# A change to a kernel

A Trainium2 kernel in Tile for eight cores. Each change is traced through the code before it is run; then its result is given, and at the end why.

## The inputs

From the reference program:

~~~python
kernel_name = 'mk_perceiver_d1_seqx_r4_faea43'
~~~

The reference program's inputs, by name, type and shape, before any split over the cores:

~~~text
x: bfloat16 [8, 64, 256]
ctx_1024: bfloat16 [8, 1601, 256]
L0_xattn_ln_gamma: bfloat16 [256]
L0_xattn_ln_beta: bfloat16 [256]
L0_xattn_w_q: bfloat16 [256, 1024]
L0_xattn_w_kv: bfloat16 [256, 2048]
L0_xattn_w_out: bfloat16 [1024, 256]
L0_xattn_b_out: bfloat16 [256]
L0_xattn_gate: bfloat16 [1]
L0_attn_Wq: bfloat16 [256, 512]
L0_attn_Wk: bfloat16 [256, 512]
L0_attn_Wv: bfloat16 [256, 512]
L0_attn_Wo: bfloat16 [512, 256]
L0_attn_bo: bfloat16 [256]
L0_ffn_W_router: bfloat16 [256, 8]
L0_ffn_b_router: bfloat16 [8]
L0_ffn_W1: bfloat16 [8, 256, 1024]
L0_ffn_b1: bfloat16 [8, 1024]
L0_ffn_W2: bfloat16 [8, 1024, 256]
L0_ffn_b2: bfloat16 [8, 256]
~~~

## The kernel

This version passes the check below.

~~~python
import numpy as np
from concourse import mybir
from concourse import masks
F32 = mybir.dt.float32
BF = mybir.dt.bfloat16
HF = mybir.dt.float16
AF = mybir.ActivationFunctionType
ALU = mybir.AluOpType
EPS = 1e-5
NWARM = 7
OB_SCALE = 1.0 / 512
LN_K = 2.0 ** -60
SUM_S = (15.6, 1e6)
SUM_A = (1e-15, 1e15)
LOG_V = 16.5
def input_shard_spec():
    b = (("core_a", "core_b", "hbm"), None, None)
    return {"x": b, "ctx_1024": b}
def kernel(tc, ins, outs):
    nc = tc.nc
    out = outs[0]
    ET = mybir.EngineType
    pe, dve, act, pool, sp = nc.tensor, nc.vector, nc.scalar, nc.gpsimd, nc.sync
    NT = 64
    KT = 13
    KK = [128] * 12 + [65]
    with (
        tc.sbuf_pool(name="w", bufs=1) as W,
        tc.sbuf_pool(name="pt", bufs=4) as PT,
        tc.psum_pool(name="ps", bufs=1) as PS,
        tc.manual_schedule(engines={ET.PE, ET.DVE, ET.Activation, ET.Pool, ET.SP}),
    ):
        def wt(shape, dt, name):
            return W.tile(shape, dt, name=name)
        n_ps = [0]
        def ps(shape, dt, tag, bufs):
            n_ps[0] += 1
            return PS.tile(shape, dt, tag=tag, bufs=bufs, name=f"{tag}{n_ps[0]}")
        def psm(shape, dt=F32):
            return ps(shape, dt, "m", 2)
        def pss(shape, dt=F32):
            return ps(shape, dt, "s", 3)
        x_sb = wt([NT, 256], BF, "x_sb")
        sp.dma_start(out=x_sb[:], in_=ins["x"][0])
        gb4 = wt([4, 128], BF, "gb4")
        sp.dma_start(out=gb4[0:2, :], in_=ins["L0_xattn_ln_gamma"].rearrange("(t p) -> t p", p=128))
        pool.dma_start(out=gb4[2:4, :], in_=ins["L0_xattn_ln_beta"].rearrange("(t p) -> t p", p=128))
        wq = wt([128, 2, 1024], BF, "wq")
        wkv = wt([128, 2, 2048], BF, "wkv")
        wq_d = ins["L0_xattn_w_q"].rearrange("(t p) c -> p t c", p=128)
        wkv_d = ins["L0_xattn_w_kv"].rearrange("(t p) c -> p t c", p=128)
        ctx = wt([128, KT, 256], BF, "ctx")
        ctx_d = ins["ctx_1024"][0]
        ctx_main = ctx_d[0:1536, :].rearrange("(p k) d -> p k d", k=12)
        sp.dma_start(out=wkv[:, :, 0:512], in_=wkv_d[:, :, 0:512])
        sp.dma_start(out=wq[:, :, 0:512], in_=wq_d[:, :, 0:512])
        sp.dma_start(out=ctx[:, 0:4, :], in_=ctx_main[:, 0:4, :])
        sp.dma_start(out=ctx[:, 4:8, :], in_=ctx_main[:, 4:8, :])
        sp.dma_start(out=ctx[:, 8:12, :], in_=ctx_main[:, 8:12, :])
        sp.dma_start(out=ctx[0:65, 12, :], in_=ctx_d[1536:1601, :])
        sp.dma_start(out=wkv[:, :, 512:1024], in_=wkv_d[:, :, 512:1024])
        sp.dma_start(out=wq[:, :, 512:1024], in_=wq_d[:, :, 512:1024])
        wout = wt([128, 8, 256], BF, "wout")
        sp.dma_start(out=wout[:], in_=ins["L0_xattn_w_out"].rearrange("(t p) d -> p t d", p=128))
        sp.dma_start(out=wkv[:, :, 1024:2048], in_=wkv_d[:, :, 1024:2048])
        aw = {}
        for n in ("Wk", "Wv", "Wq"):
            aw[n] = wt([128, 2, 512], BF, "a" + n)
            sp.dma_start(out=aw[n][:], in_=ins["L0_attn_" + n].rearrange("(t p) c -> p t c", p=128))
        awo = wt([128, 4, 256], BF, "awo")
        sp.dma_start(out=awo[:], in_=ins["L0_attn_Wo"].rearrange("(t p) d -> p t d", p=128))
        w1 = wt([128, 8, 2, 1024], BF, "w1")
        w2 = wt([128, 8, 8, 256], BF, "w2")
        w1_d = ins["L0_ffn_W1"].rearrange("e (t p) f -> p e t f", p=128)
        w2_d = ins["L0_ffn_W2"].rearrange("e (f p) d -> p e f d", p=128)
        for e in range(8):
            sp.dma_start(out=w1[:, e], in_=w1_d[:, e])
            sp.dma_start(out=w2[:, e], in_=w2_d[:, e])
        act.preload_act_table_set("natural_log_exp_and_others")
        wz = wt([128, 512], BF, "wz")
        dve.memset(wz[:], 0.0)
        eps1 = wt([128, 1], F32, "eps1")
        dve.memset(eps1[:], EPS)
        epsd = wt([128, 1], F32, "epsd")
        dve.memset(epsd[:], EPS * EPS)
        ones = wt([128, 128], BF, "ones")
        dve.memset(ones[:], 1.0)
        qbd = wt([128, 8, 2, 64], HF, "qbd")
        dve.memset(qbd[:], 0.0)
        ident = wt([128, 128], BF, "ident")
        masks.make_identity(nc, ident[:])
        identf = wt([128, 128], HF, "identf")
        dve.tensor_copy(identf[:], ident[:])
        gate = wt([128, 1], BF, "gate")
        pool.dma_start(out=gate[:], in_=ins["L0_xattn_gate"].rearrange("(o c) -> o c", o=1).broadcast_to([128, 1]))
        bout = wt([1, 256], BF, "bout")
        pool.dma_start(out=bout[:], in_=ins["L0_xattn_b_out"].rearrange("(o c) -> o c", o=1))
        sel = wt([128, 8, 64], BF, "sel")
        pool.memset(sel[:], 0.0)
        pool.affine_select(out=sel[:], in_=sel[:], compare_op=ALU.not_equal, fill=1.0, base=0,
                           pattern=[[-1, 8], [0, 64]], channel_multiplier=1)
        b1r = wt([64, 128], BF, "b1r")
        b1 = wt([128, 8, 128], BF, "b1")
        pool.memset(b1[:], 0.0)
        bpad = wt([128, 2, 257], HF, "bpad")
        pool.memset(bpad[:], 0.0)
        brp = wt([128, 8], BF, "brp")
        pool.memset(brp[:], 0.0)
        b2 = wt([128, 256], BF, "b2")
        pool.memset(b2[:], 0.0)
        abo = wt([1, 256], BF, "abo")
        pool.dma_start(out=abo[:], in_=ins["L0_attn_bo"].rearrange("(o c) -> o c", o=1))
        pool.dma_start(out=brp[0:1], in_=ins["L0_ffn_b_router"].rearrange("(o c) -> o c", o=1))
        wr = wt([128, 2, 8], BF, "wr")
        pool.dma_start(out=wr[:], in_=ins["L0_ffn_W_router"].rearrange("(t p) e -> p t e", p=128))
        pool.dma_start(out=b1[0:8], in_=ins["L0_ffn_b1"].rearrange("e (f p) -> f e p", p=128))
        pool.dma_start(out=b1r[:], in_=ins["L0_ffn_b1"].rearrange("e (f p) -> (e f) p", p=128))
        pool.dma_start(out=b2[0:8], in_=ins["L0_ffn_b2"][:, :])
        cbd = wt([128, 4, 2, 64], BF, "cbd")
        pool.memset(cbd[:], 0.0)
        bd8 = wt([128, 128], BF, "bd8")
        pool.memset(bd8[:], 0.0)
        pool.memset(bd8[0:64, 0:64], 8.0)
        pool.memset(bd8[64:128, 64:128], 8.0)
        iota8 = wt([128, 8], F32, "iota8")
        pool.iota(iota8[:], pattern=[[1, 8]], base=0, channel_multiplier=0,
                  allow_small_or_imprecise_dtypes=True)
        def dummies(dst, n):
            for _ in range(n):
                pe.matmul(dst, lhsT=wz[:, 0:128], rhs=wz[:, 0:dst.shape[-1]], start=True, stop=True)
        wp = ps([128, 512], F32, "o0", 1)
        dummies(wp[:], NWARM - 1)
        gtp = psm([128, 4], BF)
        pe.transpose(gtp[:], gb4[:], ident[0:4, 0:4])
        dummies(wp[:], 1)
        dummies(wp[:, 0:256], 1)
        st0 = wt([NT, 6], F32, "st0")
        dve.bn_stats(st0[:], x_sb[:])
        mv0 = wt([NT, 2], F32, "mv0")
        dve.bn_aggr(mv0[:], st0[:])
        lv0 = wt([NT, 1], F32, "lv0")
        act.activation(lv0[:], mv0[:, 1:2], AF.Ln, bias=epsd[0:NT, :], scale=1.0 + EPS)
        r0 = wt([NT, 1], F32, "r0")
        act.activation(r0[:], lv0[:], AF.Exp, scale=-0.5)
        gb = wt([128, 4], F32, "gb")
        dve.tensor_copy(gb[:], gtp[:])
        xh0 = wt([NT, 256], HF, "xh0")
        dve.tensor_scalar(xh0[:], x_sb[:], mv0[:, 0:1], r0[:], ALU.subtract, ALU.mult)
        tp0 = [psm([128, 64], HF), ps([128, 64], HF, "o1", 1)]
        for t in range(2):
            pe.transpose(tp0[t][:], xh0[:, t * 128:(t + 1) * 128], identf[0:64, 0:64])
        xT0 = wt([128, 2, 64], HF, "xT0")
        dve.tensor_scalar(xT0[:, 0, :], tp0[0][:], gb[:, 0:1], gb[:, 2:3], ALU.mult, ALU.add)
        act.activation(xT0[:, 1, :], tp0[1][:], AF.Identity, bias=gb[:, 3:4], scale=gb[:, 1:2])
        wkT = wt([128, 8, 2, 128], BF, "wkT")
        qT = wt([128, 2, 1024], HF, "qT")
        ctxT = wt([128, KT, 2, 128], BF, "ctxT")
        def make_wkT(g, cp):
            p = pss([128, 2, 2, 128], BF) if g < 2 else psm([128, 2, 2, 128], BF)
            for j in range(2):
                for t in range(2):
                    c = (g * 2 + j) * 128
                    pe.transpose(p[:, j, t, :], wkv[:, t, c:c + 128], ident[:])
            cp(wkT[:, g * 2:g * 2 + 2], p[:])
        def make_q(hf):
            for g in range(2):
                p = psm([128, 2, 64])
                for j in range(2):
                    c = (hf * 4 + g * 2 + j) * 128
                    for t in range(2):
                        pe.matmul(p[:, j, :], lhsT=wq[:, t, c:c + 128], rhs=xT0[:, t, :], start=t == 0, stop=t == 1)
                h2 = slice(hf * 4 + g * 2, hf * 4 + g * 2 + 2)
                for par in range(2):
                    hp = slice(par * 64, par * 64 + 64)
                    dve.tensor_copy(qbd[hp, h2, par, :], p[hp])
        def make_qt(hf, t, cp):
            p = psm([128, 4, 128])
            for j in range(4):
                i = hf * 4 + j
                pe.matmul(p[:, j, :], lhsT=wkT[:, i, t, :], rhs=qbd[:, i].rearrange("p a b -> p (a b)"), start=True, stop=True)
            cp(qT[:, t, hf * 512:(hf + 1) * 512], p[:].rearrange("p a b -> p (a b)"))
        def make_ctxT(g, cp):
            p = pss([128, 2, 2, 128], BF) if g == 0 else ps([128, 2, 2, 128], BF, "o1", 1) if g == 1 else psm([128, 2, 2, 128], BF)
            for k in range(g * 2, min(g * 2 + 2, KT)):
                n = KK[k]
                for t in range(2):
                    pe.transpose(p[:, k - g * 2, t, 0:n], ctx[0:n, k, t * 128:(t + 1) * 128], ident[0:n, 0:n])
            def evac():
                if g == 6:
                    cp(ctxT[:, 12, :, 0:65], p[:, 0, :, 0:65])
                else:
                    cp(ctxT[:, g * 2:g * 2 + 2], p[:])
            if g == 1:
                return evac
            evac()
        dcp, acp = dve.tensor_copy, act.copy
        make_wkT(0, acp)
        make_q(0)
        make_wkT(1, acp)
        make_ctxT(0, acp)
        evac1 = make_ctxT(1, dcp)
        make_qt(0, 0, dcp)
        make_qt(0, 1, acp)
        evac1()
        dummies(wp[:], 2)
        x1 = ps([128, 257], F32, "x1", 1)
        vT = wt([128, 8, 64], HF, "vT")
        cen = {}
        def centre_sum(key, src, n, i0, i1):
            if key not in cen:
                cen[key] = wt([128, n], F32, key + "s"), wt([128, n], F32, key + "m"), wt([128, n, 257], HF, key + "c")
            dve.reduce_sum(cen[key][0][:, i0:i1], src[:, i0:i1, :], axis=mybir.AxisListType.X)
        def centre(key, src, i0, i1):
            sm_, mn, dst = cen[key]
            n = i1 - i0
            pool.tensor_scalar(mn[:, i0:i1], sm_[:, i0:i1], 1.0 / 256, None, ALU.mult)
            pool.tensor_sub(dst[:, i0:i1, 0:256], src[:, i0:i1, :], mn[:, i0:i1].unsqueeze(2).broadcast_to([128, n, 256]))
            pool.tensor_copy(dst[:, i0:i1, 256], mn[:, i0:i1])
        def centre_bias(src, name, n, scale):
            s1 = wt([1, 1], F32, name + "s")
            dve.reduce_sum(s1[:], src[:], axis=mybir.AxisListType.X)
            m1 = wt([1, 1], F32, name + "m")
            dve.tensor_scalar(m1[:], s1[:], 1.0 / 256, None, ALU.mult)
            dst = bpad[0:1, n, :]
            dve.tensor_scalar(dst[:, 0:256], src[:], m1[:], scale, ALU.subtract, ALU.mult)
            dve.tensor_scalar(dst[:, 256:257], m1[:], scale, None, ALU.mult)
        tg = wt([128, 1], F32, "tg")
        tge = wt([128, 1], F32, "tge")
        tgs = wt([128, 1], F32, "tgs")
        xcf = wt([NT, 257], F32, "xcf")
        xch = wt([NT, 257], HF, "xch")
        xcl = wt([NT, 257], HF, "xcl")
        def prep_gate():
            act.activation(tge[:], gate[:], AF.Exp, scale=2.0)
            dve.tensor_scalar(tge[:], tge[:], 1.0, None, ALU.add)
            dve.reciprocal(tge[:], tge[:])
            dve.tensor_scalar(tg[:], tge[:], -2.0, 1.0, ALU.mult, ALU.add)
            dve.tensor_scalar(tgs[:], tg[:], LN_K / OB_SCALE, None, ALU.mult)
        def prep_x():
            pool.tensor_scalar(xcf[:, 0:256], x_sb[:], mv0[:, 0:1], None, ALU.subtract)
            pool.tensor_copy(xcf[:, 256:257], mv0[:, 0:1])
            pool.tensor_copy(xch[:], xcf[:])
            pool.tensor_sub(xcl[:], xcf[:], xch[:])
        def x1_init():
            for src_, st in ((xch, True), (xcl, False)):
                for par in range(2):
                    pe.matmul(x1[par * 64:par * 64 + 64, :], lhsT=identf[0:64, 0:64], rhs=src_[:], start=st, stop=False)
            for n in range(2):
                for par in range(2):
                    pe.matmul(x1[par * 64:par * 64 + 64, :], lhsT=sel[:, 0, :], rhs=bpad[:, n, :], start=False, stop=False)
        pts, o_t, acc_t, sm_t, ob_t, rinv_t, lsm_t = {}, {}, {}, {}, {}, {}, {}
        def score(i):
            hf, k = divmod(i, KT)
            n = KK[k]
            hs = slice(hf * 512, (hf + 1) * 512)
            s = pss([128, 512])
            for t in range(2):
                pe.matmul(s[0:n], lhsT=ctxT[:, k, t, 0:n], rhs=qT[:, t, hs], start=t == 0, stop=t == 1)
            p = PT.tile([128, 8, 64], BF, tag="p", name=f"p{hf}_{k}")
            act.activation(p[0:n].rearrange("p a b -> p (a b)"), s[0:n], AF.Exp, scale=0.125)
            pts[i] = p
        def accum(i):
            hf, k = divmod(i, KT)
            pf = pts[i][:].rearrange("p a b -> p (a b)")
            if k == 0:
                acc_t[hf] = wt([128, 512], F32, f"acc{hf}"), wt([128, 8, 64], BF, f"accb{hf}")
            acc, accb = acc_t[hf]
            if k == 1:
                dve.tensor_add(acc[:], pts[i - 1][:].rearrange("p a b -> p (a b)"), pf)
            elif 1 < k < 11:
                dve.tensor_add(acc[:], acc[:], pf)
            elif k == 11:
                dve.tensor_add(accb[:].rearrange("p a b -> p (a b)"), acc[:], pf)
        def av(i, t):
            hf, k = divmod(i, KT)
            n = KK[k]
            if k == 0 and t == 0:
                o_t[hf] = [ps([128, 512], F32, f"o{t_}", 1) for t_ in range(2)]
            pe.matmul(o_t[hf][t][:], lhsT=ctx[0:n, k, t * 128:(t + 1) * 128],
                      rhs=pts[i][0:n].rearrange("p a b -> p (a b)"), start=k == 0, stop=k == KT - 1)
        def sums(hf):
            sm = psm([128, 4, 64])
            accb = acc_t[hf][1]
            last = pts[hf * KT + 12]
            for par in range(2):
                dst = sm[par * 64:(par + 1) * 64]
                pe.matmul(dst, lhsT=ones[:, 0:64], rhs=accb[:, par::2, :], start=True, stop=False)
                pe.matmul(dst, lhsT=ones[0:65, 0:64], rhs=last[0:65, par::2, :], start=False, stop=True)
            sm_t[hf] = sm
        def evac_o0(hf):
            ob_t[hf] = wt([128, 2, 512], HF, f"ob{hf}")
            dve.tensor_scalar(ob_t[hf][:, 0, :], o_t[hf][0][:], OB_SCALE, None, ALU.mult)
        def evac_o1(hf):
            for c in range(2):
                cs = slice(c * 256, c * 256 + 256)
                act.activation(ob_t[hf][:, 1, cs], o_t[hf][1][:, cs], AF.Copy, scale=OB_SCALE)
        def rsum_ln(hf):
            lsm_t[hf] = wt([128, 4, 64], F32, f"lsm{hf}")
            act.activation(lsm_t[hf][:], sm_t[hf][:], AF.Ln, scale=LN_K)
        def rsum(hf):
            rinv_t[hf] = wt([128, 4, 64], F32, f"rinv{hf}")
            act.activation(rinv_t[hf][:], lsm_t[hf][:], AF.Exp, scale=-1.0)
        def vproj(hf):
            ob = ob_t[hf]
            vps = []
            for c in range(2):
                vp = psm([128, 2, 64])
                vps.append(vp)
                for j in range(2):
                    for t in range(2):
                        for par in range(2):
                            hh = 2 * (2 * c + j) + par
                            cv = 1024 + (hf * 8 + hh) * 64
                            pe.matmul(vp[par * 64:(par + 1) * 64, j, :], lhsT=wkv[:, t, cv:cv + 64],
                                      rhs=ob[:, t, hh * 64:(hh + 1) * 64], start=t == 0, stop=t == 1)
            for c in range(2):
                cs = slice(c * 2, c * 2 + 2)
                dve.scalar_tensor_tensor(vT[:, hf * 4 + c * 2:hf * 4 + c * 2 + 2], in0=vps[c][:], scalar=tgs[:], in1=rinv_t[hf][:, cs], op0=ALU.mult, op1=ALU.mult)
        def outproj(hf, js=range(4)):
            woutc = cen["wout"][2]
            for j in js:
                i = hf * 4 + j
                for par in range(2):
                    pe.matmul(x1[par * 64:par * 64 + 64, :], lhsT=vT[:, i, :], rhs=woutc[:, i, :], start=False, stop=i == 7)
        b1T = wt([128, 64], BF, "b1T")
        brb = wt([128, 8], F32, "brb")
        def make_brb():
            p = psm([128, 8])
            pe.matmul(p[:], lhsT=ones[:], rhs=brp[:], start=True, stop=True)
            dve.tensor_copy(brb[:], p[:])
        def make_b1T():
            p = psm([128, 64], BF)
            pe.transpose(p[:], b1r[:], ident[0:64, 0:64])
            dve.tensor_copy(b1T[:], p[:])
        def biases():
            centre_bias(bout, "bo", 0, tg[0:1, :])
            centre_bias(abo, "abo", 1, 1.0)
        def csum(key, *rows):
            src, n = (wout, 8) if key == "wout" else (awo, 4)
            return [lambda i=i: centre_sum(key, src, n, i, i + 1) for i in rows]
        def cen_rows(key, a, b):
            return [lambda: centre(key, wout if key == "wout" else awo, a, b)]
        fine = wt([128, 4, 64], F32, "fine")
        n_checks = [0]
        def check_dist(src, lo, hi, shape):
            g = wt(shape, F32, f"chk{n_checks[0]}")
            n_checks[0] += 1
            pool.tensor_scalar(g[:], src, lo, hi, ALU.max, ALU.min)
            pool.tensor_sub(g[:], src, g[:])
            return g, shape
        def check_add(gs):
            g, shape = gs
            v = fine[:] if len(shape) == 3 else fine[:, 0, 0:shape[1]]
            if n_checks[0] == 1:
                pool.tensor_scalar(v, g[:], 0.0, None, ALU.is_equal)
            else:
                pool.tensor_scalar(g[:], g[:], 0.0, None, ALU.is_equal)
                pool.tensor_mul(v, v, g[:])
        def check(*args):
            check_add(check_dist(*args))
        extra = {
            0: [lambda: make_ctxT(2, acp), prep_x],
            1: [lambda: make_wkT(2, acp)],
            2: [lambda: make_ctxT(3, acp)],
            3: [lambda: make_wkT(3, acp), prep_gate],
            4: [lambda: make_ctxT(4, acp)] + csum("wout", 0),
            5: [lambda: make_q(1)],
            6: [lambda: make_ctxT(5, acp)] + csum("wout", 1),
            7: [lambda: make_qt(1, 0, dcp)],
            8: [lambda: make_ctxT(6, acp)] + csum("wout", 2),
            9: [lambda: make_qt(1, 1, acp)] + csum("wout", 3) + cen_rows("wout", 0, 4),
            10: csum("wout", 4),
            13: [lambda: rsum_ln(0), lambda: rsum(0)],
            14: [lambda: vproj(0), lambda: check(rinv_t[0][:], 1 / LN_K / SUM_S[1], 1 / LN_K / SUM_S[0], [128, 4, 64])],
            15: [biases],
            16: csum("wout", 5),
            17: csum("wout", 6),
            18: [x1_init] + csum("wout", 7) + cen_rows("wout", 4, 8),
            19: csum("awo", 0),
            20: [lambda: outproj(0)] + csum("awo", 1),
            21: csum("awo", 2),
            22: csum("awo", 3) + cen_rows("awo", 0, 4) + [make_b1T, make_brb],
        }
        score(0)
        score(1)
        accum(0)
        for i in range(2 * KT):
            if i + 2 < 2 * KT:
                score(i + 2)
            k = i % KT
            hf = i // KT
            av(i, 0)
            if k == 12:
                evac_o0(hf)
                sums(hf)
                if hf:
                    rsum_ln(1)
                    rsum(1)
                av(i - 1, 1)
                av(i, 1)
                evac_o1(hf)
            elif k != 11:
                av(i, 1)
            if i + 1 < 2 * KT:
                accum(i + 1)
            for f in extra.get(i, ()):
                f()
        xs = ps([128, 2, 64], F32, "o0", 1)
        def b1_init(e):
            pe.matmul(hb[e][:].rearrange("p a b -> p (a b)"), lhsT=b1[:, e, :], rhs=sel[:].rearrange("p a b -> p (a b)"), start=True, stop=True)
        def xs_outproj(hf):
            for i in range(hf * 4, hf * 4 + 4):
                for t in range(2):
                    pe.matmul(xs[:, t, :], lhsT=cen["wout"][2][:, i, t * 128:(t + 1) * 128], rhs=vT[:, i, :], start=False, stop=i == 7, skip_group_check=True)
        def rstd(src, name, fill=lambda: None):
            n = 65
            st = psm([128, n])
            sqr = wt([128, 2, 2, 64], BF, name + "sqr")
            s4 = src[:].unsqueeze(2).broadcast_to([128, 2, 2, 64])
            dve.tensor_mul(sqr[:], s4, s4)
            rh = sqr[:, :, 0, :]
            fill()
            for t in range(2):
                pe.matmul(st[:, 64:65], lhsT=sqr[:, t].rearrange("p a b -> p (a b)"), rhs=ones[:, 0:1], start=t == 0, stop=t == 1)
            for t in range(2):
                pe.matmul(st[:, 0:64], lhsT=ones[:], rhs=rh[:, t, :], start=t == 0, stop=t == 1)
            lv = wt([128, n], F32, name + "lv")
            act.activation(lv[:], st[:], AF.Ln, bias=eps1[:], scale=1.0 / 256)
            r = wt([128, n], F32, name + "r")
            act.activation(r[:], lv[:], AF.Exp, scale=-0.5)
            return r, lv
        pe.matmul(xs[:].rearrange("p a b -> p (a b)"), lhsT=wz[:, 0:128], rhs=wz[:, 0:128], start=True, stop=False, skip_group_check=True)
        for t in range(2):
            tsl = slice(t * 128, t * 128 + 128)
            pe.matmul(xs[:, t, :], lhsT=xch[:, tsl], rhs=identf[0:64, 0:64], start=False, stop=False, skip_group_check=True)
            pe.matmul(xs[:, t, :], lhsT=xcl[:, tsl], rhs=identf[0:64, 0:64], start=False, stop=False, skip_group_check=True)
        for t in range(2):
            pe.matmul(xs[:, t, :], lhsT=bpad[:, 0, t * 128:t * 128 + 128], rhs=sel[:, 0, :], start=False, stop=False, skip_group_check=True)
        vproj(1)
        xs_outproj(0)
        check(rinv_t[1][:], 1 / LN_K / SUM_S[1], 1 / LN_K / SUM_S[0], [128, 4, 64])
        xs_outproj(1)
        xT1 = wt([128, 2, 64], HF, "xT1")
        dve.tensor_copy(xT1[:], xs[:])
        outproj(1, range(3))
        pq = psm([128, 4, 64])
        def pq_mm(js):
            for j in js:
                for t in range(2):
                    pe.matmul(pq[:, j, :], lhsT=aw["Wq"][:, t, j * 128:(j + 1) * 128], rhs=xT1[:, t, :], start=t == 0, stop=t == 1)
        r1, lv1 = rstd(xT1, "l1", lambda: pq_mm(range(2)))
        pq_mm(range(2, 4))
        pk = pss([128, 4, 64])
        pv = pss([128, 4, 64])
        for dst, n in ((pk, "Wk"), (pv, "Wv")):
            for t in range(2):
                for par in range(2):
                    pe.matmul(dst[par * 64:par * 64 + 64], lhsT=xT1[:, t, :],
                              rhs=aw[n][:, t, :].rearrange("p (j a d) -> p j a d", a=2, d=64)[:, :, par, :], start=t == 0, stop=t == 1)
        outproj(1, range(3, 4))
        hb = {2: ps([128, 8, 64], F32, "o1", 1)}
        b1_init(2)
        qr = wt([128, 4, 64], F32, "qr")
        dve.tensor_mul(qr[:], pq[:], r1[:, 0:64].unsqueeze(1).broadcast_to([128, 4, 64]))
        ek = wt([128, 4, 64], BF, "ek")
        act.activation(ek[:], pk[:], AF.Exp, scale=r1[:, 64:65])
        vv = wt([128, 4, 64], HF, "vv")
        dve.tensor_scalar(vv[:], pv[:], r1[:, 64:65], None, ALU.mult)
        eq = wt([128, 4, 64], BF, "eq")
        act.activation(eq[:], qr[:], AF.Exp)
        cp = [pss([128, 4 * 64]) for _ in range(2)]
        sk = psm([128, 4])
        rk = wt([128, 4], F32, "rk")
        for par in range(2):
            hp = slice(par * 64, par * 64 + 64)
            for j in range(4):
                pe.matmul(sk[hp, j:j + 1], lhsT=ek[hp, j, :], rhs=ones[hp, 0:1], start=True, stop=True)
        dve.reciprocal(rk[:], sk[:])
        eqk = wt([128, 4, 64], BF, "eqk")
        sq = psm([128, 4, 64])
        dve.tensor_mul(eqk[:], eq[:], rk[:].unsqueeze(2).broadcast_to([128, 4, 64]))
        for j in range(4):
            for par in range(2):
                hp = slice(par * 64, par * 64 + 64)
                pe.matmul(cp[par][hp, j * 64:j * 64 + 64], lhsT=ek[hp, j, :], rhs=vv[hp, j, :], start=True, stop=True)
        pe.matmul(sq[:], lhsT=bd8[:], rhs=eq[:], start=True, stop=True)
        act.copy(cbd[0:64, :, 0, :], cp[0][0:64, 0:256].rearrange("p (a b) -> p a b", b=64))
        lsq = wt([128, 4, 64], F32, "lsq")
        act.activation(lsq[:], sq[:], AF.Ln, scale=LN_K)
        rq = wt([128, 4, 64], F32, "rq")
        act.activation(rq[:], lsq[:], AF.Exp, scale=-1.0)
        dve.tensor_copy(cbd[64:128, :, 1, :], cp[1][64:128, 0:256].rearrange("p (a b) -> p a b", b=64))
        for t in range(2):
            pe.matmul(xs[:, t, :], lhsT=bpad[:, 1, t * 128:t * 128 + 128], rhs=sel[:, 0, :], start=False, stop=True, skip_group_check=True)
        po = psm([128, 4, 64])
        for j in range(4):
            pe.matmul(po[:, j, :], lhsT=cbd[:, j].rearrange("p a b -> p (a b)"), rhs=eqk[:, j, :], start=True, stop=True)
        hb[0] = pss([128, 8, 64])
        hb[1] = pss([128, 8, 64])
        hb[3] = pss([128, 8, 64])
        b1_init(3)
        oT = wt([128, 4, 64], HF, "oT")
        dve.scalar_tensor_tensor(oT[:], in0=po[:], scalar=LN_K, in1=rq[:], op0=ALU.mult, op1=ALU.mult)
        check(lv1[:, 64:65], -20.0, LOG_V, [128, 1])
        check(rk[:], 1 / SUM_A[1], 1 / SUM_A[0], [128, 4])
        check(rq[:], 1 / LN_K / SUM_A[1], 1 / LN_K / SUM_A[0], [128, 4, 64])
        awoc = cen["awo"][2]
        for j in range(4):
            for t in range(2):
                pe.matmul(xs[:, t, :], lhsT=awoc[:, j, t * 128:(t + 1) * 128], rhs=oT[:, j, :], start=False, stop=True, skip_group_check=True)
        hts = {}
        def w1_mm(e, rhs, fresh, f0=0, f1=8):
            for f in range(f0, f1):
                for t in range(2):
                    pe.matmul(hb[e][:, f, :], lhsT=w1[:, e, t, f * 128:(f + 1) * 128], rhs=rhs[:, t, :], start=fresh and t == 0, stop=t == 1, skip_group_check=True)
        def h_tile(e):
            hts[e] = PT.tile([128, 8, 64], BF, tag="h", bufs=8, name=f"hT{e}")
            return hts[e]
        xr2 = wt([128, 2, 64], HF, "xr2")
        dve.tensor_copy(xr2[:], xs[:])
        for j in range(4):
            for par in range(2):
                pe.matmul(x1[par * 64:par * 64 + 64, :], lhsT=oT[:, j, :], rhs=awoc[:, j, :], start=False, stop=True, skip_group_check=True)
        lg = psm([128, 8])
        for t in range(2):
            for par in range(2):
                pe.matmul(lg[par * 64:par * 64 + 64, :], lhsT=xr2[:, t, :], rhs=wr[:, t, :], start=t == 0, stop=t == 1)
        r2, lv2 = rstd(xr2, "l2", lambda: w1_mm(0, xr2, True, 0, 3))
        w1_mm(0, xr2, True, 3, 8)
        xT2 = wt([128, 2, 64], HF, "xT2")
        dve.tensor_mul(xT2[:], xr2[:], r2[:, 0:64].unsqueeze(1).broadcast_to([128, 2, 64]))
        w1_mm(1, xr2, True)
        flag = wt([1, 1], mybir.dt.int32, "flag")
        flagf = wt([1, 1], F32, "flagf")
        raw_h = {}
        def raw_scale(e):
            hr = wt([128, 8, 64], F32, f"hr{e}")
            dve.tensor_mul(hr[:], hb[e][:], r2[:, 0:64].unsqueeze(1).broadcast_to([128, 8, 64]))
            return hr
        check(lv2[:, 64:65], -20.0, LOG_V, [128, 1])
        def raw_relu(e, hr):
            ha = PT.tile([128, 8, 64], BF, tag="ha", bufs=3, name=f"ha{e}")
            pool.tensor_add(ha[:], hr[:], b1T[:, e * 8:e * 8 + 8].unsqueeze(2).broadcast_to([128, 8, 64]))
            raw_h[e] = ha
        x2m = wt([128, 1], F32, "x2m")
        act.copy(x2m[:], x1[:, 256:257])
        x2s = wt([128, 128], F32, "x2s")
        for dh in range(2):
            hp = slice(dh * 64, dh * 64 + 64)
            act.activation(x2s[hp, :], x1[hp, dh * 128:(dh + 1) * 128], AF.Identity, bias=x2m[hp, :])
        hb[4] = ps([128, 8, 64], F32, "o0", 1)
        b1_init(4)
        ls = wt([128, 8], F32, "ls")
        dve.scalar_tensor_tensor(ls[:], in0=lg[:], scalar=r2[:, 64:65], in1=brb[:], op0=ALU.mult, op1=ALU.add)
        m8 = wt([128, 8], F32, "m8")
        i8 = wt([128, 8], mybir.dt.uint32, "i8")
        dve.max_with_indices(m8[:], i8[:], ls[:])
        nm = wt([128, 1], F32, "nm")
        dve.tensor_scalar(nm[:], m8[:, 0:1], -1.0, None, ALU.mult)
        e8 = wt([128, 8], F32, "e8")
        act.activation(e8[:], ls[:], AF.Exp, bias=nm[:])
        i8f = wt([128, 2], F32, "i8f")
        dve.tensor_copy(i8f[:], i8[:, 0:2])
        for e in range(2):
            raw_relu(e, raw_scale(e))
        k1 = wt([128, 8], F32, "k1")
        k2 = wt([128, 8], F32, "k2")
        dve.tensor_scalar(k1[:], iota8[:], i8f[:, 0:1], None, ALU.is_equal)
        dve.scalar_tensor_tensor(k2[:], in0=iota8[:], scalar=i8f[:, 1:2], in1=k1[:], op0=ALU.is_equal, op1=ALU.add)
        e2 = wt([128, 8], F32, "e2")
        dve.tensor_mul(e2[:], e8[:], k2[:])
        es = wt([128, 1], F32, "es")
        dve.reduce_sum(es[:], e2[:], axis=mybir.AxisListType.X)
        rs = wt([128, 1], F32, "rs")
        dve.reciprocal(rs[:], es[:])
        wg = wt([128, 8], F32, "wg")
        dve.tensor_scalar(wg[:], e2[:], rs[:], None, ALU.mult)
        mine = wt([NT, 256], BF, "mine")
        accs = [wt([128, 128], F32, f"ya{i}") for i in range(7)]
        prev = x2s
        last_e = 7
        n_bad = None
        def up(e):
            if e >= 5:
                hb[e] = ps([128, 8, 64], F32, "o1", 1) if e == 5 else pss([128, 8, 64])
            w1_mm(e, xT2, e >= 5)
            hT = h_tile(e)
            if e < 5:
                act.activation(hT[:], hb[e][:], AF.Relu)
            else:
                ha = PT.tile([128, 8, 64], BF, tag="ha", bufs=3, name=f"ha{e}")
                dve.tensor_add(ha[:], hb[e][:], b1T[:, e * 8:e * 8 + 8].unsqueeze(2).broadcast_to([128, 8, 64]))
                act.activation(hT[:], ha[:], AF.Relu)
        def down(e):
            nonlocal prev
            y = ps([128, 128], F32, "o0", 1) if e == 4 else pss([128, 128]) if e < 2 else psm([128, 128])
            for dh in range(2):
                pe.matmul(y[dh * 64:(dh + 1) * 64, :], lhsT=sel[:, e, :], rhs=b2[:, dh * 128:(dh + 1) * 128], start=True, stop=False)
            for f in range(8):
                for dh in range(2):
                    pe.matmul(y[dh * 64:(dh + 1) * 64, :], lhsT=hts[e][:, f, :], rhs=w2[:, e, f, dh * 128:(dh + 1) * 128], start=False, stop=f == 7)
            if e == last_e:
                nonlocal n_bad
                n_bad = nc.values_load(flag[:], engines=(ET.PE, ET.DVE, ET.Activation), min_val=0, max_val=1,
                                       skip_runtime_bounds_check_because="the flag is the 0 or 1 result of a comparison")
            if e != last_e:
                dve.scalar_tensor_tensor(accs[e][:], in0=y[:], scalar=wg[:, e:e + 1], in1=prev[:], op0=ALU.mult, op1=ALU.add)
                prev = accs[e]
            else:
                for dh in range(2):
                    hp = slice(dh * 64, dh * 64 + 64)
                    dve.scalar_tensor_tensor(mine[:, dh * 128:(dh + 1) * 128], in0=y[hp, :], scalar=wg[hp, e:e + 1], in1=prev[hp, :], op0=ALU.mult, op1=ALU.add)
        for e in range(2, 8):
            up(e)
            if e == 4:
                for r in range(2):
                    act.activation(h_tile(r)[:], raw_h[r][:], AF.Relu)
        pool.tensor_add(fine[:, 0:2], fine[:, 0:2], fine[:, 2:4])
        fineb = wt([128, 64], BF, "fineb")
        pool.tensor_add(fineb[:], fine[:, 0, :], fine[:, 1, :])
        for e in (2, 3, 4, 0):
            down(e)
        fl = ps([1, 64], F32, "x1", 1)
        pe.matmul(fl[:], lhsT=ones[:, 0:1], rhs=fineb[:], start=True, stop=True)
        down(1)
        dve.reduce_sum(flagf[:], fl[:], axis=mybir.AxisListType.X)
        dve.tensor_scalar(flag[:], flagf[:], 128 * 256 - 0.5, None, ALU.is_lt)
        for e in (5, 6, 7):
            down(e)
        def slow_path():
            XA = mybir.AxisListType.X
            def split(dst, lo, src):
                act.copy(dst, src)
                dve.tensor_sub(lo, src, dst)
            qf = wt([128, 2, 64], F32, "z_qf")
            q2 = [wt([128, 2, 64], BF, f"z_q{i}") for i in range(2)]
            qtf = wt([128, 2, 128], F32, "z_qtf")
            qt2 = [wt([128, 2, 128], BF, f"z_qt{i}") for i in range(2)]
            pr = wt([128, KT * 128], BF, "z_pr")
            mx4 = wt([128, 4], F32, "z_mx4")
            mx = wt([128, 1], F32, "z_mx")
            sm4 = wt([128, 4], F32, "z_sm4")
            sm1 = wt([128, 1], F32, "z_sm")
            on = wt([128, 256], HF, "z_on")
            onT = wt([128, 2, 128], HF, "z_onT")
            vTs = wt([128, 8, 64], HF, "z_vT")
            dve.memset(qf[:], 0.0)
            dve.memset(pr[:], 0.0)
            xz = ps([128, 257], F32, "x1", 1)
            for i in range(8):
                c = i * 128
                p = psm([128, 64])
                for t in range(2):
                    pe.matmul(p[:], lhsT=wq[:, t, c:c + 128], rhs=xT0[:, t, :], start=t == 0, stop=t == 1)
                for par in range(2):
                    hp = slice(par * 64, par * 64 + 64)
                    act.copy(qf[hp, par, :], p[hp, :])
                split(q2[0][:], q2[1][:], qf[:])
                p = psm([128, 2, 128])
                for t in range(2):
                    for n in range(2):
                        pe.matmul(p[:, t, :], lhsT=wkT[:, i, t, :], rhs=q2[n][:].rearrange("p a b -> p (a b)"), start=n == 0, stop=n == 1)
                act.copy(qtf[:], p[:])
                split(qt2[0][:], qt2[1][:], qtf[:])
                grp = []
                for g in range(4):
                    ks = range(g * 4, min(g * 4 + 4, KT))
                    s = pss([128, 512]) if g < 3 else ps([128, 512], F32, "o0", 1)
                    for k in ks:
                        n = KK[k]
                        off = (k - g * 4) * 128
                        for t in range(2):
                            for h in range(2):
                                pe.matmul(s[:, off:off + n], lhsT=qt2[h][:, t, :], rhs=ctxT[:, k, t, 0:n],
                                          start=t + h == 0, stop=t + h == 2)
                    w = sum(KK[k] for k in ks)
                    grp.append((s, w))
                    dve.reduce_max(mx4[:, g:g + 1], s[:, 0:w], axis=XA)
                dve.reduce_max(mx[:], mx4[:], axis=XA)
                act.mul(mx[:], mx[:], -0.125)
                for g, (s, w) in enumerate(grp):
                    act.activation(pr[:, g * 512:g * 512 + w], s[:, 0:w], AF.Exp, bias=mx[:], scale=0.125, accum_out=sm4[:, g:g + 1])
                dve.reduce_sum(sm1[:], sm4[:], axis=XA)
                dve.reciprocal(sm1[:], sm1[:])
                o = psm([128, 256])
                for k in range(KT):
                    n = KK[k]
                    tp = pss([128, 128], BF)
                    pe.transpose(tp[0:n, :], pr[:, k * 128:k * 128 + n], ident[:])
                    pT = PT.tile([128, 128], BF, tag="pT", bufs=2, name=f"z_pT{i}_{k}")
                    act.copy(pT[0:n, :], tp[0:n, :])
                    pe.matmul(o[:], lhsT=pT[0:n, :], rhs=ctx[0:n, k, :], start=k == 0, stop=k == KT - 1)
                act.activation(on[:], o[:], AF.Copy, scale=sm1[:])
                tp = psm([128, 2, 128], HF)
                for t in range(2):
                    pe.transpose(tp[:, t, :], on[:, t * 128:(t + 1) * 128], identf[:])
                act.copy(onT[:], tp[:])
                vp = psm([128, 64])
                for par in range(2):
                    cv = 1024 + (2 * i + par) * 64
                    for t in range(2):
                        pe.matmul(vp[par * 64:par * 64 + 64, :], lhsT=wkv[:, t, cv:cv + 64],
                                  rhs=onT[:, t, par * 64:par * 64 + 64], start=t == 0, stop=t == 1)
                act.activation(vTs[:, i, :], vp[:], AF.Copy, scale=tg[:])
            for src_, st in ((xch, True), (xcl, False)):
                for par in range(2):
                    pe.matmul(xz[par * 64:par * 64 + 64, :], lhsT=identf[0:64, 0:64], rhs=src_[:], start=st, stop=False)
            for n in range(2):
                for par in range(2):
                    pe.matmul(xz[par * 64:par * 64 + 64, :], lhsT=sel[:, 0, :], rhs=bpad[:, n, :], start=False, stop=False)
            for i in range(8):
                for par in range(2):
                    pe.matmul(xz[par * 64:par * 64 + 64, :], lhsT=vTs[:, i, :], rhs=cen["wout"][2][:, i, :], start=False, stop=i == 7)
            xs_ = wt([128, 257], F32, "z_x")
            act.copy(xs_[:], xz[:])
            nx, nq = acc_t[0][0][:, 0:256], acc_t[0][0][:, 256:512]
            def norm_T(drop_bias, name):
                xc, sq_ = nx, nq
                ss = wt([128, 1], F32, name + "s")
                if drop_bias:
                    ab = psm([128, 256])
                    for par in range(2):
                        pe.matmul(ab[par * 64:par * 64 + 64, :], lhsT=sel[:, 0, :], rhs=bpad[:, 1, 0:256], start=True, stop=True)
                    dve.tensor_sub(xc, xs_[:, 0:256], ab[:])
                else:
                    act.copy(xc, xs_[:, 0:256])
                dve.tensor_mul(sq_, xc, xc)
                dve.reduce_sum(ss[:], sq_, axis=XA)
                act.activation(ss[:], ss[:], AF.Ln, bias=eps1[:], scale=1.0 / 256)
                act.activation(ss[:], ss[:], AF.Exp, scale=-0.5)
                xh = wt([128, 256], HF, name + "h")
                dve.tensor_scalar(xh[:], xc, ss[:], None, ALU.mult)
                tp_ = psm([128, 2, 64], HF)
                for t in range(2):
                    pe.transpose(tp_[:, t, :], xh[0:64, t * 128:(t + 1) * 128], identf[0:64, 0:64])
                xT = wt([128, 2, 64], HF, name + "T")
                act.copy(xT[:], tp_[:])
                return xT
            xT1s = norm_T(True, "z_1")
            kT = psm([128, 4, 64])
            for j in range(4):
                for t in range(2):
                    pe.matmul(kT[:, j, :], lhsT=aw["Wk"][:, t, j * 128:(j + 1) * 128], rhs=xT1s[:, t, :], start=t == 0, stop=t == 1)
            kf = acc_t[1][0][:, 0:256].rearrange("p (a b) -> p a b", b=64)
            kb = wt([128, 4, 64], BF, "z_kb")
            m4 = wt([128, 4], F32, "z_m4")
            act.copy(kf, kT[:])
            dve.reduce_max(m4[:], kf, axis=XA)
            dve.tensor_sub(kf, kf, m4[:].unsqueeze(2).broadcast_to([128, 4, 64]))
            act.activation(kf, kf, AF.Exp)
            dve.reduce_sum(m4[:], kf, axis=XA)
            dve.reciprocal(m4[:], m4[:])
            dve.tensor_mul(kb[:], kf, m4[:].unsqueeze(2).broadcast_to([128, 4, 64]))
            kn = wt([64, 4, 128], BF, "z_kn")
            tp = psm([64, 4, 128], BF)
            for j in range(4):
                pe.transpose(tp[:, j, :], kb[:, j, :], ident[:])
            act.copy(kn[:], tp[:])
            vq = {}
            for n in ("Wv", "Wq"):
                s = pss([64, 512])
                for t in range(2):
                    pe.matmul(s[:], lhsT=xT1s[:, t, :], rhs=aw[n][:, t, :], start=t == 0, stop=t == 1)
                vq[n] = wt([64, 8, 64], HF if n == "Wv" else F32, "z_" + n)
                act.copy(vq[n][:].rearrange("p a b -> p (a b)"), s[:])
            qn = vq["Wq"]
            m8s = wt([64, 8], F32, "z_m8")
            qb = wt([64, 8, 64], BF, "z_qb")
            dve.reduce_max(m8s[:], qn[:], axis=XA)
            dve.tensor_sub(qn[:], qn[:], m8s[:].unsqueeze(2).broadcast_to([64, 8, 64]))
            act.activation(qn[:], qn[:], AF.Exp)
            dve.reduce_sum(m8s[:], qn[:], axis=XA)
            dve.reciprocal(m8s[:], m8s[:])
            dve.tensor_scalar(m8s[:], m8s[:], 0.125, None, ALU.mult)
            dve.tensor_mul(qb[:], qn[:], m8s[:].unsqueeze(2).broadcast_to([64, 8, 64]))
            tp = psm([128, 4, 64], BF)
            for j in range(4):
                pe.transpose(tp[:, j, :], qb[:, 2 * j:2 * j + 2, :].rearrange("p a b -> p (a b)"), ident[0:64, 0:64])
            qbT = wt([128, 4, 64], BF, "z_qbT")
            act.copy(qbT[:], tp[:])
            c_ = pss([128, 4, 128])
            vfl = vq["Wv"][:].rearrange("p a b -> p (a b)")
            for j in range(4):
                pe.matmul(c_[:, j, :], lhsT=kn[:, j, :], rhs=vfl[:, j * 128:(j + 1) * 128], start=True, stop=True)
            for par in range(2):
                hp = slice(par * 64, par * 64 + 64)
                act.copy(cbd[hp, :, par, :], c_[hp, :, par * 64:par * 64 + 64])
            po_ = psm([128, 4, 64])
            for j in range(4):
                pe.matmul(po_[:, j, :], lhsT=cbd[:, j].rearrange("p a b -> p (a b)"), rhs=qbT[:, j, :], start=True, stop=True)
            oTs = wt([128, 4, 64], HF, "z_oT")
            act.copy(oTs[:], po_[:])
            xz = ps([128, 257], F32, "x1", 1)
            for j in range(4):
                for par in range(2):
                    pe.matmul(xz[par * 64:par * 64 + 64, :], lhsT=oTs[:, j, :], rhs=cen["awo"][2][:, j, :], start=j == 0, stop=j == 3)
            dve.tensor_add(xs_[:], xs_[:], xz[:])
            xT2s = norm_T(False, "z_2")
            l_ = psm([128, 8])
            for t in range(2):
                for par in range(2):
                    pe.matmul(l_[par * 64:par * 64 + 64, :], lhsT=xT2s[:, t, :], rhs=wr[:, t, :], start=t == 0, stop=t == 1)
            dve.tensor_add(ls[:], l_[:], brb[:])
            dve.max_with_indices(m8[:], i8[:], ls[:])
            dve.tensor_scalar(nm[:], m8[:, 0:1], -1.0, None, ALU.mult)
            act.activation(e8[:], ls[:], AF.Exp, bias=nm[:])
            dve.tensor_copy(i8f[:], i8[:, 0:2])
            dve.tensor_scalar(k1[:], iota8[:], i8f[:, 0:1], None, ALU.is_equal)
            dve.scalar_tensor_tensor(k2[:], in0=iota8[:], scalar=i8f[:, 1:2], in1=k1[:], op0=ALU.is_equal, op1=ALU.add)
            dve.tensor_mul(e2[:], e8[:], k2[:])
            dve.reduce_sum(es[:], e2[:], axis=XA)
            dve.reciprocal(rs[:], es[:])
            dve.tensor_scalar(wg[:], e2[:], rs[:], None, ALU.mult)
            y_ = wt([128, 128], F32, "z_y")
            for dh in range(2):
                hp = slice(dh * 64, dh * 64 + 64)
                dve.tensor_scalar(y_[hp, :], xs_[hp, dh * 128:(dh + 1) * 128], xs_[hp, 256:257], None, ALU.add)
            hz = hts[0]
            for e in range(8):
                h = pss([128, 8, 64])
                pe.matmul(h[:].rearrange("p a b -> p (a b)"), lhsT=b1[:, e, :], rhs=sel[:].rearrange("p a b -> p (a b)"), start=True, stop=True)
                for f in range(8):
                    for t in range(2):
                        pe.matmul(h[:, f, :], lhsT=w1[:, e, t, f * 128:(f + 1) * 128], rhs=xT2s[:, t, :], start=False, stop=t == 1, skip_group_check=True)
                act.activation(hz[:], h[:], AF.Relu)
                y = psm([128, 128])
                for dh in range(2):
                    pe.matmul(y[dh * 64:(dh + 1) * 64, :], lhsT=sel[:, e, :], rhs=b2[:, dh * 128:(dh + 1) * 128], start=True, stop=False)
                for f in range(8):
                    for dh in range(2):
                        pe.matmul(y[dh * 64:(dh + 1) * 64, :], lhsT=hz[:, f, :], rhs=w2[:, e, f, dh * 128:(dh + 1) * 128], start=False, stop=f == 7)
                dve.scalar_tensor_tensor(y_[:], in0=y[:], scalar=wg[:, e:e + 1], in1=y_[:], op0=ALU.mult, op1=ALU.add)
            for dh in range(2):
                dve.tensor_copy(mine[:, dh * 128:(dh + 1) * 128], y_[dh * 64:dh * 64 + 64, :])
        with tc.If(n_bad > 0, label="slow", preferred_fallthrough_block=True):
            slow_path()
        every = wt([NT, 8, 256], BF, "every")
        with tc.collective(replica_groups=[list(range(8))], shared_outs=[every[:]], sems=1) as cc:
            (recv,) = cc.sems
            cc.remote_dma_broadcast_einops(every[:], mine[:], remote_sem=recv, repeat="R p f -> S p R f")
            cc.wait_inc(recv, 16, acquire=[every[:]])
        sp.dma_start(out=out[:, 0:32, :].rearrange("b t d -> t b d"), in_=every[0:32])
        act.dma_start(out=out[:, 32:64, :].rearrange("b t d -> t b d"), in_=every[32:64])
~~~

## The check

Each version is built for the chip and then run in the instruction-level simulator with its race detector on. The run must end, and the outputs must be finite and agree with the reference within bounds. A version can fail by a data race, a semaphore race, a deadlock, NaN or inf, wrong values, a read of memory that it has not written, or a refusal by the build. The simulator fills memory that was never written with NaN and refuses most reads of bytes that still belong to an earlier tile. Tile gives a tile its slot at its first write; tiles of one tag take their slots in the order in which the code first writes them, while other ready work may be reordered; a deadlock over slots is found when the kernel is built.

## Change 1, to the kernel above

~~~diff
--- before.py
+++ after.py
@@ -85,8 +85,7 @@
         dve.memset(epsd[:], EPS * EPS)
         ones = wt([128, 128], BF, "ones")
         dve.memset(ones[:], 1.0)
-        qbd = wt([128, 8, 2, 64], HF, "qbd")
-        dve.memset(qbd[:], 0.0)
+        qp = wt([128, 8, 64], HF, "qp")
         ident = wt([128, 128], BF, "ident")
         masks.make_identity(nc, ident[:])
         identf = wt([128, 128], HF, "identf")
@@ -133,7 +132,6 @@
         gtp = psm([128, 4], BF)
         pe.transpose(gtp[:], gb4[:], ident[0:4, 0:4])
         dummies(wp[:], 1)
-        dummies(wp[:, 0:256], 1)
         st0 = wt([NT, 6], F32, "st0")
         dve.bn_stats(st0[:], x_sb[:])
         mv0 = wt([NT, 2], F32, "mv0")
@@ -146,22 +144,28 @@
         dve.tensor_copy(gb[:], gtp[:])
         xh0 = wt([NT, 256], HF, "xh0")
         dve.tensor_scalar(xh0[:], x_sb[:], mv0[:, 0:1], r0[:], ALU.subtract, ALU.mult)
-        tp0 = [psm([128, 64], HF), ps([128, 64], HF, "o1", 1)]
-        for t in range(2):
-            pe.transpose(tp0[t][:], xh0[:, t * 128:(t + 1) * 128], identf[0:64, 0:64])
-        xT0 = wt([128, 2, 64], HF, "xT0")
-        dve.tensor_scalar(xT0[:, 0, :], tp0[0][:], gb[:, 0:1], gb[:, 2:3], ALU.mult, ALU.add)
-        act.activation(xT0[:, 1, :], tp0[1][:], AF.Identity, bias=gb[:, 3:4], scale=gb[:, 1:2])
         wkT = wt([128, 8, 2, 128], BF, "wkT")
-        qT = wt([128, 2, 1024], HF, "qT")
-        ctxT = wt([128, KT, 2, 128], BF, "ctxT")
-        def make_wkT(g, cp):
+        def make_wkT(g, cp, mid=lambda: None):
             p = pss([128, 2, 2, 128], BF) if g < 2 else psm([128, 2, 2, 128], BF)
             for j in range(2):
+                if j:
+                    mid()
                 for t in range(2):
                     c = (g * 2 + j) * 128
                     pe.transpose(p[:, j, t, :], wkv[:, t, c:c + 128], ident[:])
             cp(wkT[:, g * 2:g * 2 + 2], p[:])
+        dcp, acp = dve.tensor_copy, act.copy
+        xT0 = wt([128, 2, 64], HF, "xT0")
+        def make_xT0():
+            tp0 = [psm([128, 64], HF), ps([128, 64], HF, "o1", 1)]
+            for t in range(2):
+                pe.transpose(tp0[t][:], xh0[:, t * 128:(t + 1) * 128], identf[0:64, 0:64])
+            dve.tensor_scalar(xT0[:, 0, :], tp0[0][:], gb[:, 0:1], gb[:, 2:3], ALU.mult, ALU.add)
+            act.activation(xT0[:, 1, :], tp0[1][:], AF.Identity, bias=gb[:, 3:4], scale=gb[:, 1:2])
+        make_wkT(0, acp, make_xT0)
+        make_wkT(1, acp)
+        qT = wt([128, 2, 1024], HF, "qT")
+        ctxT = wt([128, KT, 2, 128], BF, "ctxT")
         def make_q(hf):
             for g in range(2):
                 p = psm([128, 2, 64])
@@ -170,14 +174,14 @@
                     for t in range(2):
                         pe.matmul(p[:, j, :], lhsT=wq[:, t, c:c + 128], rhs=xT0[:, t, :], start=t == 0, stop=t == 1)
                 h2 = slice(hf * 4 + g * 2, hf * 4 + g * 2 + 2)
-                for par in range(2):
-                    hp = slice(par * 64, par * 64 + 64)
-                    dve.tensor_copy(qbd[hp, h2, par, :], p[hp])
+                dve.tensor_copy(qp[:, h2, :], p[:])
         def make_qt(hf, t, cp):
             p = psm([128, 4, 128])
             for j in range(4):
                 i = hf * 4 + j
-                pe.matmul(p[:, j, :], lhsT=wkT[:, i, t, :], rhs=qbd[:, i].rearrange("p a b -> p (a b)"), start=True, stop=True)
+                for par in range(2):
+                    hp = slice(par * 64, par * 64 + 64)
+                    pe.matmul(p[:, j, par * 64:par * 64 + 64], lhsT=wkT[hp, i, t, :], rhs=qp[hp, i, :], start=True, stop=True)
             cp(qT[:, t, hf * 512:(hf + 1) * 512], p[:].rearrange("p a b -> p (a b)"))
         def make_ctxT(g, cp):
             p = pss([128, 2, 2, 128], BF) if g == 0 else ps([128, 2, 2, 128], BF, "o1", 1) if g == 1 else psm([128, 2, 2, 128], BF)
@@ -193,10 +197,7 @@
             if g == 1:
                 return evac
             evac()
-        dcp, acp = dve.tensor_copy, act.copy
-        make_wkT(0, acp)
         make_q(0)
-        make_wkT(1, acp)
         make_ctxT(0, acp)
         evac1 = make_ctxT(1, dcp)
         make_qt(0, 0, dcp)
@@ -593,7 +594,7 @@
                 act.activation(hT[:], ha[:], AF.Relu)
         def down(e):
             nonlocal prev
-            y = ps([128, 128], F32, "o0", 1) if e == 4 else pss([128, 128]) if e < 2 else psm([128, 128])
+            y = ps([128, 128], F32, f"o{e // 7}", 1) if e in (4, 7) else pss([128, 128]) if e < 2 else psm([128, 128])
             for dh in range(2):
                 pe.matmul(y[dh * 64:(dh + 1) * 64, :], lhsT=sel[:, e, :], rhs=b2[:, dh * 128:(dh + 1) * 128], start=True, stop=False)
             for f in range(8):
@@ -620,10 +621,10 @@
         pool.tensor_add(fineb[:], fine[:, 0, :], fine[:, 1, :])
         for e in (2, 3, 4, 0):
             down(e)
-        fl = ps([1, 64], F32, "x1", 1)
-        pe.matmul(fl[:], lhsT=ones[:, 0:1], rhs=fineb[:], start=True, stop=True)
+        fl = ps([64, 64], F32, "x1", 1)
+        pe.matmul(fl[:], lhsT=ones[:, 0:64], rhs=fineb[:], start=True, stop=True)
         down(1)
-        dve.reduce_sum(flagf[:], fl[:], axis=mybir.AxisListType.X)
+        dve.reduce_sum(flagf[:], fl[0:1, :], axis=mybir.AxisListType.X)
         dve.tensor_scalar(flag[:], flagf[:], 128 * 256 - 0.5, None, ALU.is_lt)
         for e in (5, 6, 7):
             down(e)
@@ -688,7 +689,7 @@
                     tp = pss([128, 128], BF)
                     pe.transpose(tp[0:n, :], pr[:, k * 128:k * 128 + n], ident[:])
                     pT = PT.tile([128, 128], BF, tag="pT", bufs=2, name=f"z_pT{i}_{k}")
-                    act.copy(pT[0:n, :], tp[0:n, :])
+                    (dve.tensor_copy if k == 12 else act.copy)(pT[0:n, :], tp[0:n, :])
                     pe.matmul(o[:], lhsT=pT[0:n, :], rhs=ctx[0:n, k, :], start=k == 0, stop=k == KT - 1)
                 act.activation(on[:], o[:], AF.Copy, scale=sm1[:])
                 tp = psm([128, 2, 128], HF)
~~~

### Trace

1. Hunks in order.
 - `qbd` [128,8,2,64] and its zero memset become `qp` [128,8,64] HF, with no memset.
 - One 256-column dummy matmul into `wp` goes.
 - The xT0 block becomes `make_xT0`, called inside `make_wkT(0, acp, make_xT0)`. `make_wkT(1)` moves ahead of `make_q(0)`.
 - `make_q` makes one copy per group. `make_qt` makes two K=64 matmuls per j in place of one K=128 matmul, into `p` (tag m).
 - `down(7)` takes its `y` from tag o1 instead of m.
 - `fl` grows to [64,64] in tag x1; row 0 of it is read.
 - In the slow path the k == 12 copy goes to DVE.

2. Who writes `qp`? `dve.tensor_copy(qp[:, h2, :], p[:])` copies [128,2,64]. For hf=0 the groups fill heads 0:2 and 2:4, and for hf=1 they fill 4:6 and 6:8. `make_qt(0, ...)` reads i = 0..3 after `make_q(0)`. `make_qt(1, ...)` runs at extra[7] and [9], after `make_q(1)` at extra[5]. Every byte read has been written, so the missing memset leaves no NaN.

3. Is the arithmetic the same? Before, columns 0:64 of the rhs held q on partitions 0:64 and zero below, and columns 64:128 the reverse. The product for par was therefore wkT[hp]ᵀ · q[hp]. The new pair writes exactly that to `p[:, j, par*64:par*64+64]`. Both carry start=True and neither accumulates onto earlier data, so the second clearing the bank's bits costs nothing. The values match.

4. Are the operands of the new matmul legal? `lhsT=wkT[hp, i, t, :]` is 64 partitions by 128 columns, `rhs=qp[hp, i, :]` is 64 by 64, and both start at partition 0 or 64. Those are allowed row positions. BF against HF was already the pairing with `qbd`.

5. Where do the two matmuls land? `p = psm([128, 4, 128])` is 4·128·4 = 2048 bytes, one whole bank.
 - j=0, par=0: row tile 0-63, output partitions 0-127, columns 0-63 of the bank.
 - j=0, par=1: row tile 64-127, output partitions 0-127, columns 64-127 of the same bank.
 - j=1: row tile 0-63 again, columns 128-191; and so on to j=3, par=1, columns 448-511.
 Eight matmuls per call alternate between two disjoint row tiles. All of them cover all four quadrants of one bank.

6. Does anything order them? They sit on one engine with no semaphore between them. The Trainium skill's TensorE page says matmuls in distinct row groups run concurrently, starting about 4 ns apart, although they start and complete in program order. That order does not keep their writes apart: a 64-column stream lasts far longer than 4 ns. The PSUM page states that different row tiles cannot access the same bank at the same time, that software must keep them apart, and that two writes from different row tiles of one tiling mode into one bank × quadrant raise the collision at four or more fp32 columns. Here there are 64 columns. Tile gives two TensorE instructions queue order only, and names precisely this as the case it does not make safe: each row tile needs its own PSUM tile. Here both row tiles share `p`.

7. Does the earlier code contain the same shape harmlessly? `sk[hp, j:j+1]` uses both row tiles in one bank, but its output partitions are also `hp`, so the quadrants are disjoint. `cp[par][hp, ...]` uses a separate tile for each par. `x1_init` and the `xs` matmuls with K=64 all read partitions 0:64, a single row tile. No existing pair has two row tiles writing the same quadrants of one bank, so the `make_qt` pair is a new kind of access.

8. Do the moved lines stall on slots? Tag s goes wkT0, wkT1, ctxT0, three slots and the same order as before. Tag m goes gtp, tp0[0], then the two tiles of `make_q`. `make_xT0` issues between the j=0 and j=1 transposes of wkT0; it needs `gb`, `xh0` and `identf`, all written above. `gtp` is freed by the `gb` copy, which precedes. On ACT the xT0 activation comes before the wkT copy, and its inputs do not depend on that copy. No cycle forms.

9. `tp0[1]` uses o1, and its reader is the xT0 activation. ctxT group 1 takes o1 next, after it. Unchanged in kind.

10. `y` for e=7: `f"o{e // 7}"` gives o0 for 4 and o1 for 7. The last o1 tile is `hb[5]`, read by the `ha` add in `up(5)`, which precedes every `down`. The slot is free.

11. `fl`: M=64 with `ones[:, 0:64]` gives 64 equal rows. `fl[0:1, :]` sums 64 values, as before. `x1` was last read by `x2s`. The 256 bytes per partition fit the slot.

12. Slow path: `dve.tensor_copy` reads PSUM `tp[0:65]` and writes `pT` in SBUF, legal for DVE. The next matmul waits on it through Tile's dependency. The removed dummy wrote only `wp`, whose later `dummies(wp[:], 2)` still runs.

13. Weighing: steps 2 to 4 and 8 to 12 leave nothing. Steps 5 and 6 leave one fault, first met in `make_qt(0, 0, dcp)`: back-to-back writes from row tiles 0 and 64 into one bank and the same quadrants, with no wait between. The forecast is a PSUM bank conflict, a data race. What could spare it is a checker that treats same-engine matmuls as ordered.

Verdict before the run: it fails with a data race (chance of passing: 33 in 100).

### Result

The version failed with a data race.

~~~text
concourse.bass_interp.WorkerRaceCondition: Worker process crashed during simulation: 1 (exit code 1), 2 (exit code 1), 3 (exit code 1), 4 (exit code 1), 5 (exit code 1), 6 (exit code 1), 7 (exit code 1), 8 (exit code 1)
Worker 1 raised bass_rust.PsumBankConflict: PSUM bank conflict (core 0): PE WRITE(m11_268) and the earlier PE WRITE(m11_268) both use PSUM bank 1, partitions 0-31, and nothing orders them: the earlier instruction is PE instruction #70 and engine PE is only synchronized with PE instructions through #44. PSUM collision: two Tensor Engine matmuls from different row tiles (stationary operands at SBUF partitions 0 and 64, tiling mode 64x128) write the same PSUM bank quadrant (partitions 0-127 and 0-127) without ordering. The PE array runs different row tiles of one tiling mode concurrently; on trn2 [cut]
Prior Instruction I-269 :  PE Matmult wait:S[DVE_88]>=11 out=[dt.float32@m11_268_set:[[512, 128], [1, 64]]] in=[dt.float16@qp_159_set:[[512, 64], [1, 64]], dt.bfloat16@wkT_223_set:[[2048, 64], [1, 128]]] start_tensor_calc=True stop_tensor_calc=True tile_size=(64, 128) tile_position=(0, 0) ldweights=False  layer=timed_kernel
Current Instruction I-270 :  PE Matmult out=[dt.float32@m11_268_set+64:[[512, 128], [1, 64]]] in=[dt.float16@qp_159_set+32768:[[512, 64], [1, 64]], dt.bfloat16@wkT_223_set+131072:[[2048, 64], [1, 128]]] start_tensor_calc=True stop_tensor_calc=True tile_size=(64, 128) tile_position=(64, 0) ldweights=False  layer=timed_kernel
Prior Instruction Traceback:
File "kernel.py", line 203, in kernel
make_qt(0, 0, dcp)
File "kernel.py", line 184, in make_qt
pe.matmul(p[:, j, par * 64:par * 64 + 64], lhsT=wkT[hp, i, t, :], rhs=qp[hp, i, :], start=True, stop=True)
~~~

## Trying a fix

Steps 5 and 6 of the trace found this fault: in `make_qt(0, 0, dcp)` I-269, tile_position (0, 0), and I-270, (64, 0), both write `m11_268` in bank 1, and PE is synchronised only through #44. Each `par` needs its own PSUM tile; regrouping by `par` would leave one unordered boundary.

~~~diff
--- before.py
+++ after.py
@@ -177,11 +177,13 @@
                 dve.tensor_copy(qp[:, h2, :], p[:])
         def make_qt(hf, t, cp):
-            p = psm([128, 4, 128])
+            p = [psm([128, 4, 64]) for _ in range(2)]
             for j in range(4):
                 i = hf * 4 + j
                 for par in range(2):
                     hp = slice(par * 64, par * 64 + 64)
-                    pe.matmul(p[:, j, par * 64:par * 64 + 64], lhsT=wkT[hp, i, t, :], rhs=qp[hp, i, :], start=True, stop=True)
-            cp(qT[:, t, hf * 512:(hf + 1) * 512], p[:].rearrange("p a b -> p (a b)"))
+                    pe.matmul(p[par][:, j, :], lhsT=wkT[hp, i, t, :], rhs=qp[hp, i, :], start=True, stop=True)
+            qd = qT[:, t, hf * 512:(hf + 1) * 512].rearrange("p (j a d) -> p j a d", a=2, d=64)
+            for par in range(2):
+                cp(qd[:, :, par, :], p[par][:])
         def make_ctxT(g, cp):
             p = pss([128, 2, 2, 128], BF) if g == 0 else ps([128, 2, 2, 128], BF, "o1", 1) if g == 1 else psm([128, 2, 2, 128], BF)
~~~

Row tiles 0 and 64 now write separate banks, and a slot is reused only after its copy out, which orders the next call. Both m slots are live in one call, but their earlier readers stand ahead in program order, so no slot deadlock should form. The two strided copies fill all 512 columns in the old j, par, token order. What remains is a second fault that the first one hid, in the moved blocks or the later hunks. Chance of passing: 87 in 100.

The patched version passed the check.

The run confirms that `p[par]` in separate tiles removes the conflict. The patch cures the fault and keeps both K=64 matmuls, though it was not run on a chip. Each `make_qt` call now needs both m slots, so `make_qt(0, 1, acp)` waits for the copies of `make_qt(0, 0, dcp)`. No run tested the other hunks alone.

## Why change 1 failed

The rule is in the message and on the PSUM page of the Trainium skill: writes from different row tiles of one tiling mode into one bank × quadrant need an order between them, and disjoint columns do not help. Before the change the zero-padded `qbd` made one 128-row matmul per j, hence one row tile.

A chip would be harmed: that page measured error 1004 for such writes at four or more fp32 columns, and here there are 64.

The trace in hindsight. Step 6 decided it, and it holds. Step 5's bank count holds too: 4·128·4 = 2048 bytes, eight matmuls alternating row tiles. So does step 7's search for an existing pair of that kind: `sk` keeps its outputs on `hp`, in disjoint quadrants, and `cp` has a tile for each par. The first result settles step 13's doubt whether a checker might take same-engine matmuls as ordered: for these two row tiles writing one bank and the same quadrants it does not. The lines closed in steps 8 to 12 stand unaltered in the patched version, while `make_qt` now draws two m slots per call. Its pass supports those steps in the simulator only, and nothing printed shows that the slow path of step 12 was executed in that run.

To carry over. When matmuls of one tiling mode use different row tiles, as when a K=128 matmul is split into K=64 halves at partitions 0 and 64, check that they do not write the same PSUM bank and quadrant with nothing but queue order between them. Different columns do not separate them. Separate banks or disjoint quadrants do, and so does a wait between the two writes; in Tile a PSUM tile for each row tile gives separate banks.
